# A change to a kernel

A Trainium2 kernel in raw Bass. Each change is traced through the code before it is run; then its result is given, and at the end why.

## The inputs

From the reference program:

~~~python
kernel_name = 'mk_early_fusion_embed_d1_tok_img512_r4_f5a298'
~~~

The reference program's inputs, by name, type and shape:

~~~text
x: float32 [64, 3, 224, 224]
x_txt: int32 [64, 128]
L0_tok_W: float32 [128, 2352]
L0_tok_b: float32 [128]
L0_tok_class_token: float32 [1, 128]
L0_tok_pos_embed: float32 [65, 128]
L0_txt_W: float32 [128, 5]
L0_txt_b: float32 [128]
L0_attn_w_qkv: float32 [384, 128]
L0_attn_w_proj: float32 [128, 128]
L0_attn_b_proj: float32 [128]
L0_ffn_gate_Wk: float32 [128, 128]
L0_ffn_gate_bk: float32 [128]
L0_ffn_expert_queries: float32 [8, 128]
L0_ffn_Wqkv: float32 [8, 384, 128]
L0_ffn_bqkv: float32 [8, 384]
L0_ffn_Wo: float32 [8, 128, 128]
L0_ffn_bo: float32 [8, 128]
L0_ffn_g1: float32 [8, 128]
L0_ffn_be1: float32 [8, 128]
L0_ffn_W1: float32 [8, 512, 128]
L0_ffn_bf1: float32 [8, 512]
L0_ffn_W2: float32 [8, 128, 512]
L0_ffn_bf2: float32 [8, 128]
L0_ffn_g2: float32 [8, 128]
L0_ffn_be2: float32 [8, 128]
~~~

## The kernel

This version passes the check below. Parts that the changes do not touch are left out, as marked.

~~~python
from contextlib import ExitStack
import concourse.bass as bass
from concourse import mybir
F32 = mybir.dt.float32
F16 = mybir.dt.float16
BF16 = mybir.dt.bfloat16
I32 = mybir.dt.int32
ALU = mybir.AluOpType
ACT = mybir.ActivationFunctionType
AX = mybir.AxisListType.X
B = 64
D = 128
H = 8
DH = D // H
NP = 64
NCLS = 5
SEQT = 128
SEQ = 1 + NP + SEQT
NT = 1 + NP + NCLS
NTP = NT + 1
T0 = 1 + NP
SEGS = 64
SEGL = -(-SEQ // SEGS)
TOPK = 4
NSENT = 8 - TOPK
RW = SEGS + NSENT
UB = 8
NU = B // UB
UC = UB * NT
HC = UC // 2
RP = 112
RT = H * NT // RP
QC = H * NT + 128 - RP
E = 8
F = 512
FCH = F // D
KP = 112
KJ = 3 * 28 * 28 // KP
SCALE = DH ** -0.5
LN_EXP = "natural_log_exp_and_others"
EPS = 1e-5
NSTEP = UB + 3
WITHIN = {6: 1}
NPART = 3
CONST = dict(C=D, J=D, I=D, mask=H * NT, A=SEGS, tcol=NTP, M4=SEGS, MT=NTP, tval=1)
SHARED = dict(wq=D, wk=D, wv=D, wp=D, gwk=D, eq=E, be2=D, pos=1 + NP, txtw=NCLS,
              bp=1, tokb=1, cls=1, txtb=1, gbk=1)
EATT = dict(wq=D, wk=D, wv=D, bq=1, bk=1, bv=1)
EFFN = dict(wo=D, w1=F, w2=F, pick=D, bo=1, g1=1, be1=1, bf1=FCH, bf2=1, g2=1)
def columns(block):
    at, out = 0, {}
    for name, n in block.items():
        out[name] = (at, at + n)
        at += n
    return out, at
CCOL, CW = columns(CONST)
SCOL, SW = columns(SHARED)
ACOL, AW = columns(EATT)
FCOL, FW = columns(EFFN)
def build(nc, x_in, xt_in, xr_in, const_in, shared_in, tokw_in, eatt_in, effn_in, out):
    with ExitStack() as ctx:
        def sb(name, shape, dt=F32):
            return ctx.enter_context(nc.sbuf_tensor(name, shape, dt))
        def sem(name):
            return ctx.enter_context(nc.semaphore(name))
# ... lines 66 to 89 left out
        xn = sb("xn", [128, UC])
        sq = sb("sq", [128, UC])
        sqf = sb("sqf", [128, UC])
        rs = sb("rs", [128, UC])
        rsf = sb("rsf", [128, UC])
# ... lines 95 to 118 left out
        cwo = sb("cwo", [128, D + 1])
        pick16 = sb("pick16", [NPART * E, D], BF16)
# ... lines 121 to 123 left out
        x1 = sb("x1", [128, UC])
        g = sb("g", [128, 2, UC])
        acc = sb("acc", [128, UC])
        gate = sb("gate", [RP, 6, RT, E])
# ... lines 128 to 134 left out
        gate_t16 = sb("gate_t16", [NPART * E, UC], BF16)
        htok = sb("htok", [NT, UB, D])
        outtext = sb("outtext", [SEQT, UB, D])
        pA = ctx.enter_context(nc.psum_tensor("pA", [128, 2, 512], F32))
        pB = ctx.enter_context(nc.psum_tensor("pB", [128, 2, 512], F32))
        pS = ctx.enter_context(nc.psum_tensor("pS", [128, 2, 512], F32))
        pP = ctx.enter_context(nc.psum_tensor("pP", [128, 2, 512], F32))
        PTL = 4
        PR0 = 256
        pAu, pBu = pA[:, :, 0:HC], pB[:, :, 0:HC]
        CREDIT = 3
# ... lines 146 to 153 left out
        s_eatt = [sem(f"s_eatt{i}") for i in range(2)]
        s_effn = [sem(f"s_effn{i}") for i in range(2)]
# ... lines 156 to 165 left out
             "g_max", "g_exp", "g_gate", "g_gt", "g_gte", "g_b2", "g_acc", "o_t", "o_te", "o_x", "o_xe", "o_st"))
        (a_q, a_k, a_qf, a_kf, a_qh, a_kh, a_ql, a_kl, a_v, a_ve,
         f_wo, f_y, f_c1, f_sq1, f_v1, f_r1, f_z, f_x1, f_h2, f_y2, f_c2, f_sq2, f_v2, f_r2, f_g, f_rg, f_t, f_acc,
         a_bv, f_cw, f_cwe, f_pick) = (
            sem(n) for n in (
                "a_q", "a_k", "a_qf", "a_kf", "a_qh", "a_kh", "a_ql", "a_kl", "a_v", "a_ve",
                "f_wo", "f_y", "f_c1", "f_sq1", "f_v1", "f_r1", "f_z", "f_x1", "f_h2", "f_y2", "f_c2", "f_sq2",
                "f_v2", "f_r2", "f_g", "f_rg", "f_t", "f_acc", "a_bv", "f_cw", "f_cwe", "f_pick"))
        f_w1 = [[sem(f"f_w1_{i}_{k}") for k in range(2)] for i in range(FCH)]
        f_ge = [[sem(f"f_ge_{i}_{k}") for k in range(2)] for i in range(FCH)]
        f_l1, f_l2, n1_l, n2_l = (sem(n) for n in ("f_l1", "f_l2", "n1_l", "n2_l"))
# ... lines 177 to 180 left out
        u_chain = sem("u_chain")
        def cc(name, p=128, a=0, b=None):
            lo, hi = CCOL[name]
            return const[0:p, lo + a:(hi if b is None else lo + b)]
        def sc(name, p=128, a=0, b=None):
            lo, hi = SCOL[name]
            return shared[0:p, lo + a:(hi if b is None else lo + b)]
        def ea(par, name, a=0, b=None):
            lo, hi = ACOL[name]
            return eatt[par][:, lo + a:(hi if b is None else lo + b)]
        def ef(par, name, a=0, b=None, p=128):
            lo, hi = FCOL[name]
            return effn[par][0:p, lo + a:(hi if b is None else lo + b)]
        def halves(t):
            return t.rearrange("p (k c) -> p k c", k=2)
# ... lines 196 to 208 left out
                def load_att(e):
                    sp.wait_ge(a_kf, u * 8 + max(e - 1, 0))
                    sp.wait_ge(a_ve, u * 8 + max(e - 1, 0))
                    sp.dma_start(eatt[e % 2][:, :], eatt_in[e]).then_inc(s_eatt[e % 2], 16)
# ... lines 213 to 232 left out
        def _(pe):
            mm = nc.tensor.matmul
            def over_halves(psum, lhsT, rhs, start=True, stop=True):
                for k in range(2):
                    last = mm(psum[:, k, 0:HC], lhsT, halves(rhs)[:, k], start=start, stop=stop)
                return last
            def weigh_values(N, b, par):
                img = b % UB
                pe.wait_ge(pt_main, N + b + 1 + CREDIT)
                pe.wait_ge(pt_rest, N + b + 1 + CREDIT)
                pe.wait_ge(ctx_ready, N + b + CREDIT)
                for h in range(H):
                    s = 32 * (h // 2)
                    v = vtok[par][:, img * H // 2 + h // 2, 32 * (h % 2):32 * (h % 2) + 32]
                    last = mm(pP[s:s + 32, 1, 0:NT], v, probs_t[:, b % 2, h * NT:(h + 1) * NT],
                              start=(h % 2 == 0), stop=(h % 2 == 1), tile_position=(0, s))
                last.then_inc(ctx_done, 1)
            def transpose_probs(N, b):
                pe.wait_ge(norm_ready, N + b + 1 + CREDIT)
                pe.wait_ge(pt_main, N + b + CREDIT)
                pe.wait_ge(pt_rest, N + b + CREDIT)
                pe.wait_ge(ctx_ready, N + b - 1 + CREDIT)
                for j in reversed(range(RT)):
                    o = pP[0:NT, 0, j * RP:(j + 1) * RP] if j < PTL else pP[0:NT, 1, PR0:PR0 + RP]
                    last = nc.tensor.transpose(o, probs[0:RP, b % 4, j, 0:NT], cc("I", RP, 0, RP))
                last.then_inc(pt_done, 1)
            def scores(N, b, par):
                pe.wait_ge(qx_ready, N + b + 1 + CREDIT)
                pe.wait_ge(qxl_ready, N + b + 1 + CREDIT)
                pe.wait_ge(max_ready, N + b - 1 + CREDIT)
                mm(pS[:, b % 2, 0:RT * NT], ones16[0:3, :], lnn[:, b:b + 1, :].broadcast_to((3, RT, NT)), start=True, stop=False,
                   skip_group_check=True)
                for j in range(RT):
                    o = pS[:, b % 2, j * NT:(j + 1) * NT]
                    rows = slice(j * RP, j * RP + 128)
                    cols = slice(b * NT, (b + 1) * NT)
                    mm(o, qxh[:, b % 2, rows], kh[:, par, cols], start=False, stop=False, skip_group_check=True)
                    mm(o, qxh[:, b % 2, rows], kl[:, par, cols], start=False, stop=False, skip_group_check=True)
                    last = mm(o, qxl[:, b % 2, rows], kh[:, par, cols], start=False, stop=True, skip_group_check=True)
                last.then_inc(scores_done, 1)
            def project_qk(par):
                over_halves(pA, ea(par, "wq"), xn[:, :]).then_inc(a_q, 1)
                over_halves(pB, ea(par, "wk"), xn[:, :]).then_inc(a_k, 1)
            def project_v(par):
                for b in range(UB):
                    last = mm(pA[0:NT, b // 4, (b % 4) * D:(b % 4 + 1) * D], xn[:, b * NT:(b + 1) * NT], ea(par, "wv"),
                              start=True, stop=True)
                last.then_inc(a_v, 1)
            def gate_rows(G):
                pe.wait_ge(f_l2, G)
                pe.wait_ge(f_pick, G)
                over_halves(pB, pick16[:, :], gate_t16[:, :]).then_inc(f_g, 1)
            def body(N, G, par, next_weights, ffn_weights, att=True, closing=True):
                ffn = ffn_weights is not None
                def attend(i):
                    if att:
                        scores(N, i, par)
                    if (-3 if ffn else 0) <= i - 3 < (UB if att else 0):
                        weigh_values(N, i - 3, par if i >= 3 else 1 - par)
                    if (-2 if ffn else 0) <= i - 2 < (UB if att else 0):
                        transpose_probs(N, i - 2)
                if att:
                    pe.wait_ge(a_kl, G + 1)
                    pe.wait_ge(a_kh, G + 1)
                    pe.wait_ge(a_ve, G + 1)
                for i in range(UB):
                    if not (ffn and i in WITHIN):
                        attend(i)
                    if i == 0 and closing:
                        gate_rows(G - 1)
                    if i == 1:
                        if ffn:
                            pe.wait_ge(s_effn[1 - par], ffn_weights)
                            pe.wait_ge(f_t, G - 1)
                            mm(pA[:, 0, HC:HC + D], ef(1 - par, "wo"), cc("C"), start=True, stop=True)
                            mm(pA[:, 0, HC + D:HC + D + 1], cc("C"), ef(1 - par, "bo"), start=True, stop=True).then_inc(f_cw, 1)
                        if next_weights is not None:
                            pe.wait_ge(s_eatt[1 - par], next_weights)
                            project_qk(1 - par)
                    if i == 2 and next_weights is not None:
                        pe.wait_ge(a_qf, G + 2)
                        if ffn:
                            pe.wait_ge(f_cwe, G)
                        project_v(1 - par)
                    if not ffn:
                        continue
                    if i == 3:
                        pe.wait_ge(ctx_ready, N + CREDIT)
                        pe.wait_ge(f_cwe, G)
                        if next_weights is not None:
                            pe.wait_ge(a_kf, G + 2)
                        over_halves(pB, cwo[:, 0:D], cx[:, 1 - par, :, :].rearrange("p b t -> p (b t)")).then_inc(f_wo, 1)
                    elif i == 4:
                        pe.wait_ge(f_sq1, G)
                        if next_weights is not None:
                            pe.wait_ge(a_ve, G + 2)
                        over_halves(pA, cc("J"), sqf[:, :]).then_inc(f_v1, 1)
                    elif i == 5:
                        pe.wait_ge(f_x1, G)
                        for c in range(FCH + 1):
                            for hf in range(2):
# ... lines 334 to 340 left out
                                              start=(c == 1), stop=(c == FCH), skip_group_check=True)
                            if c >= 1:
                                last.then_inc(f_w2p[c - 1], 1)
                            if att and c in WITHIN.values():
                                attend([i for i in WITHIN if WITHIN[i] == c][0])
                    elif i == 6:
                        pe.wait_ge(f_y2, G)
                        over_halves(pA, cc("C"), y[:, :]).then_inc(f_c2, 1)
                    elif i == 7:
                        pe.wait_ge(f_sq2, G)
                        over_halves(pB, cc("J"), sqf[:, :]).then_inc(f_v2, 1)
                if not att:
                    gate_rows(G)
            pe.wait_ge(s_const, 16)
            pe.wait_ge(s_tokw, 16)
            pe.wait_ge(s_shared, 16)
            pe.wait_ge(s_init, 1)
            with pe.Fori(0, NU) as u:
                for hf in range(2):
                    pe.wait_ge(s_patch[hf], (u + 1) * 16)
                    if hf == 0:
                        pe.wait_ge(f_t, u * 8)
                        pe.wait_ge(o_te, u)
                    for j in range(KJ):
# ... lines 365 to 367 left out
                pe.wait_ge(o_xe, u)
                pe.wait_ge(f_rg, u * 8)
                for k in range(2):
                    last = mm(pB[0:SEGS, k, 0:4 * NTP], segof[:, :], onehot[:, 4 * k:4 * k + 4, :].rearrange("p b t -> p (b t)"),
# ... lines 372 to 401 left out
                NB = pe.snap(u * 72)
                LB = pe.snap(u * 8)
# ... lines 404 to 485 left out
        def _(act):
            def A(out_, in_, f, **kw):
                return nc.scalar.activation(out_, in_, f, **kw)
            def evac_probs(N, b):
                act.wait_ge(pt_done, N + b + 1 + CREDIT)
                act.wait_ge(ctx_done, N + b - 1 + CREDIT)
                A(probs_t[:, b % 2, 0:PTL * RP], pP[0:NT, 0, 0:PTL * RP], ACT.Copy).then_inc(pt_main, 1)
                A(probs_t[:, b % 2, PTL * RP:RT * RP], pP[0:NT, 1, PR0:PR0 + RP], ACT.Copy).then_inc(pt_rest, 1)
            def evac_ctx(N, b, par, bias=True, last=False):
                act.wait_ge(ctx_done, N + b + 1 + CREDIT)
                if not last:
                    act.wait_ge(pt_done, N + b + 2 + CREDIT)
                kw = dict(bias=bvc[:, par:par + 1]) if bias else {}
                A(cx[:, par, b % UB, :], pP[:, 1, 0:NT], ACT.Identity, **kw).then_inc(ctx_ready, 1)
            def exps(N, b):
                act.wait_ge(max_ready, N + b + 1 + CREDIT)
                p = probs[0:RP, b % 4, :, 0:NT]
                A(p, p, ACT.Exp).then_inc(exp_done, 1)
            def project_q(G, par):
                act.wait_ge(a_q, G + 1)
                A(halves(qf[:, :]), pAu, ACT.Identity, bias=ea(par, "bq"), scale=1.0).then_inc(a_qf, 1)
            def project_k(G, par):
                act.wait_ge(a_kf, G + 1)
                A(kh[:, par, :], kf[:, :], ACT.Copy).then_inc(a_kh, 1)
            def spread(par):
                return vtok[par][:, :, :].rearrange("p q (a d) -> p q a d", a=4)[:, :, 0:4:3, :]
            def project_v(N, G, par):
                act.wait_ge(ctx_ready, N + CREDIT)
                A(bvc[:, par:par + 1], ea(par, "bv"), ACT.Copy).then_inc(a_bv, 1)
                act.wait_ge(a_bv, G + 1)
                act.wait_ge(a_v, G + 1)
                A(spread(par), pA[0:NT, :, :].rearrange("p k (q a d) -> p (k q) a d", a=2, d=DH), ACT.Copy).then_inc(a_ve, 1)
            def rstd(psum, buf, v, l, r, n):
                act.wait_ge(v, n)
                A(halves(buf[:, :]), psum, ACT.Ln, bias=epsc[:, 0:1]).then_inc(l, 1)
                act.wait_ge(l, n)
                A(buf[:, :], buf[:, :], ACT.Exp, scale=-0.5).then_inc(r, 1)
            def body(N, G, par, next_weights, ffn_weights, att=True):
                ffn = ffn_weights is not None
                def evacs(i):
                    if (-2 if ffn else 0) <= i - 2 < (UB if att else 0):
                        evac_probs(N, i - 2)
                    if (-3 if ffn else 0) <= i - 3 < (UB if att else 0):
                        evac_ctx(N, i - 3, par if i >= 3 else 1 - par, last=(not att and i == 2))
                for i in range(UB):
                    if not (ffn and i in WITHIN):
                        evacs(i)
                    if ffn and i == 4:
                        act.wait_ge(f_y, G)
                        A(sqf[:, :], y[:, :], ACT.Square).then_inc(f_sq1, 1)
                    if ffn and i == 5:
                        rstd(pAu, rsf, f_v1, f_l1, f_r1, G)
                    if att:
                        exps(N, i)
                    if next_weights is not None:
                        if i == 1:
                            act.wait_ge(s_eatt[1 - par], next_weights)
                            project_q(G + 1, 1 - par)
                        elif i == 2:
                            project_k(G + 1, 1 - par)
                        elif i == 3:
                            project_v(N, G + 1, 1 - par)
                    if not ffn:
                        continue
                    if i == 5:
                        act.preload_act_table_set("gelu_and_others")
                        act.wait_ge(s_effn[1 - par], ffn_weights)
                        for c in range(FCH):
                            if c >= 2:
                                act.wait_ge(f_w2p[c - 2], G)
                            for hf in range(2):
                                act.wait_ge(f_w1[c][hf], G)
                                A(halves(g[:, c % 2, :])[:, hf], pA[:, hf, 0:HC], ACT.Gelu, bias=ef(1 - par, "bf1", c, c + 1))\
                                    .then_inc(f_ge[c][hf], 1)
                            if att and c in WITHIN.values():
                                evacs([i for i in WITHIN if WITHIN[i] == c][0])
                        act.wait_ge(f_w2p[FCH - 1], G)
                        A(halves(z[:, :]), pBu, ACT.Gelu, bias=ef(1 - par, "bf2")).then_inc(f_h2, 1)
                        act.preload_act_table_set(LN_EXP)
                    elif i == 6:
                        act.wait_ge(f_c2, G)
                        A(halves(sqf[:, :]), pAu, ACT.Square).then_inc(f_sq2, 1)
                    elif i == 7:
                        rstd(pBu, rsf, f_v2, f_l2, f_r2, G)
            for s in (exp_done, pt_rest, pt_main, ctx_ready):
                act.sem_inc(s, CREDIT)
            act.wait_ge(s_const, 16)
            act.wait_ge(s_init, 1)
            act.preload_act_table_set(LN_EXP)
            with act.Fori(0, NU) as u:
                act.wait_ge(u_ln, u + 1)
                A(lnw[:, 2, :], lnw[:, 1, :], ACT.Ln).then_inc(u_lne, 1)
                act.wait_ge(n1_c, u + 1)
                A(halves(sq[:, :]), pBu, ACT.Square).then_inc(n1_sq, 1)
                rstd(pAu, rs, n1_v, n1_l, n1_r, u + 1)
                act.wait_ge(l_kt, u + 1)
                A(ktok[:, :].rearrange("p (k c) -> p k c", k=2), pA[0:NT, :, :], ACT.Copy).then_inc(l_kte, 1)
                act.wait_ge(l_v, u + 1)
                A(spread(1), pA[0:NT, :, :].rearrange("p k (q a d) -> p (k q) a d", a=2, d=DH), ACT.Copy).then_inc(l_ve, 1)
                act.wait_ge(l_kc, u + 1)
                A(klm[:, :, NTP:NTP + SEGS], pB[:, 0, :].rearrange("p (b m) -> p b m", b=UB), ACT.Copy).then_inc(l_kce, 1)
                NB = act.snap(u * 72)
                LB = act.snap(u * 8)
# ... lines 589 to 602 left out
                act.wait_ge(n2_c, u + 1)
                A(halves(sq[:, :]), pBu, ACT.Square).then_inc(n2_sq, 1)
                rstd(pAu, rs, n2_v, n2_l, n2_r, u + 1)
                act.wait_ge(g_max, u + 1)
                A(gate[:, 1], gate[:, 0], ACT.Exp, scale=float(D) ** -0.5).then_inc(g_exp, 1)
                act.wait_ge(s_eatt[0], u * 64 + 16)
                G = act.snap(u * 8)
                project_q(G, 0)
                project_k(G, 0)
                project_v(act.snap(u * 72 + 8), G, 0)
                body(act.snap(u * 72 + 8), act.snap(u * 8), 0, act.snap(u * 64 + 16), None)
                body(act.snap(u * 72 + 16), act.snap(u * 8 + 1), 1, act.snap(u * 64 + 32), act.snap(u * 64 + 16))
                with act.Fori(0, 2) as t:
                    body(act.snap(u * 72 + 24 + t * 16), act.snap(u * 8 + 2 + t * 2), 0,
                         act.snap(u * 64 + t * 16 + 32), act.snap(u * 64 + t * 16 + 16))
# ... lines 618 to 623 left out
                act.wait_ge(s_out, u * 32)
                A(htok[:, :, :].rearrange("p (k b) d -> p k (b d)", k=2), pA[0:NT, :, :], ACT.Copy).then_inc(o_te, 1)
        @block.gpsimd
        def _(pool):
# ... lines 628 to 630 left out
            def norm(N, b, w):
                pool.wait_ge(rden_ready, N + b + 1 + CREDIT)
                p = probs[0:RP, b % 4, :, 0:w]
                nc.gpsimd.tensor_tensor(p, p, rden[0:RP, b % 4, :, None].broadcast_to((RP, RT, w)), ALU.mult).then_inc(norm_ready, 1)
            def mask_low(N, b, par):
                pool.wait_ge(scores_done, N + b - 1 + CREDIT)
                c = b % UB * NT
                nc.gpsimd.tensor_tensor(qxl[:, b % 2, 0:H * NT].rearrange("p (h t) -> p h t", h=H), mask16[:, :, :],
                                        ql[:, par, c:c + NT][:, None, :].broadcast_to((128, H, NT)), ALU.mult).then_inc(qxl_ready, 1)
            def low_q(G, par):
                pool.wait_ge(a_qh, G + 1)
                nc.gpsimd.tensor_tensor(ql[:, par, :], qf[:, :], qh[:, par, :], ALU.subtract).then_inc(a_ql, 1)
            def low_k(G, par):
                pool.wait_ge(a_kh, G + 1)
                nc.gpsimd.tensor_tensor(kl[:, par, :], kf[:, :], kh[:, par, :], ALU.subtract).then_inc(a_kl, 1)
            def body(N, G, par, next_weights, ffn_weights, att=True):
                for i in range(UB if att else 1):
                    if att and i + 1 < UB:
                        mask_low(N, i + 1, par)
                    elif next_weights is not None:
                        pool.wait_ge(a_ql, G + 2)
                        mask_low(N, UB, 1 - par)
                    if i >= 1 or ffn_weights is not None:
                        norm(N, i - 1, NT)
                    if next_weights is not None:
                        if i == 3:
                            low_q(G + 1, 1 - par)
                        elif i == 4:
                            low_k(G + 1, 1 - par)
            with pool.Fori(0, NU) as u:
                NB = pool.snap(u * 72)
# ... lines 662 to 679 left out
        def _(dve):
            V = nc.vector
            for s in (qx_ready, scores_done, neg_ready, den_ready, max_ready, rden_ready, pt_done, ctx_done):
                dve.sem_inc(s, CREDIT)
            def bc(ap, dim, n):
                shape = list(ap.shape)
                shape[dim] = n
                return ap.broadcast_to(tuple(shape))
# ... lines 688 to 692 left out
                lambda: V.tensor_copy(segof[:, :], cc("A")),
# ... lines 694 to 717 left out
            def mask_high(N, b, par):
                dve.wait_ge(scores_done, N + b - 1 + CREDIT)
                c = b % UB * NT
                V.tensor_tensor(qxh[:, b % 2, 0:H * NT].rearrange("p (h t) -> p h t", h=H), mask16[:, :, :],
                                bc(qh[:, par, c:c + NT][:, None, :], 1, H), ALU.mult).then_inc(qx_ready, 1)
            def less_max(N, b):
                scores_b = pS[0:RP, b % 2, 0:RT * NT].rearrange("p (j t) -> p j t", j=RT)
                dve.wait_ge(scores_done, N + b + 1 + CREDIT)
                V.tensor_reduce(negmax[0:RP, b % 2, :], scores_b, AX, ALU.max, negate=True).then_inc(neg_ready, 1)
                dve.wait_ge(neg_ready, N + b + 1 + CREDIT)
                dve.wait_ge(pt_done, N + b - 2 + CREDIT)
                V.tensor_tensor(probs[0:RP, b % 4, :, 0:NT], scores_b, bc(negmax[0:RP, b % 2, :, None], 2, NT), ALU.add)\
                    .then_inc(max_ready, 1)
            def denominators(N, b):
                dve.wait_ge(exp_done, N + b + 1 + CREDIT)
                V.tensor_reduce(den[0:RP, b % 4, :], probs[0:RP, b % 4, :, 0:NT], AX, ALU.add).then_inc(den_ready, 1)
                dve.wait_ge(den_ready, N + b + 1 + CREDIT)
                dve.wait_ge(norm_ready, N + b - 2 + CREDIT)
                V.reciprocal(rden[0:RP, b % 4, :], den[0:RP, b % 4, :]).then_inc(rden_ready, 1)
            def project_q(G, par):
                dve.wait_ge(a_qf, G + 1)
                V.tensor_copy(qh[:, par, :], qf[:, :]).then_inc(a_qh, 1)
            def project_k(G, par):
                dve.wait_ge(a_k, G + 1)
                V.tensor_scalar(halves(kf[:, :]), pBu, ea(par, "bk"), None, ALU.add).then_inc(a_kf, 1)
            def add_expert(G, par):
                dve.wait_ge(f_g, G)
                dve.wait_ge(f_r2, G)
                V.tensor_tensor(halves(rsf[:, :]), pBu, halves(rsf[:, :]), ALU.mult).then_inc(f_rg, 1)
                dve.wait_ge(f_rg, G)
                V.tensor_tensor(halves(z[:, :]), pAu, halves(rsf[:, :]), ALU.mult).then_inc(f_t, 1)
                dve.wait_ge(f_t, G)
                V.scalar_tensor_tensor(acc[:, :], z[:, :], ef(par, "g2"), acc[:, :], ALU.mult, ALU.add).then_inc(f_acc, 1)
            def body(N, G, par, next_weights, ffn_weights, att=True, closing=True):
                ffn = ffn_weights is not None
                for i in range(UB):
                    if att and i + 1 < UB:
                        mask_high(N, i + 1, par)
                    elif att and next_weights is not None:
                        dve.wait_ge(a_qh, G + 2)
                        mask_high(N, UB, 1 - par)
                    if (att and i >= 1) or (i == 0 and ffn):
                        denominators(N, i - 1)
                    if i == 5 and ffn:
                        dve.wait_ge(f_r1, G)
                        V.tensor_tensor(z[:, :], y[:, :], rsf[:, :], ALU.mult).then_inc(f_z, 1)
                        dve.wait_ge(f_z, G)
                        V.tensor_scalar(x1[:, :], z[:, :], ef(1 - par, "g1"), ef(1 - par, "be1"), ALU.mult, ALU.add).then_inc(f_x1, 1)
                    if att:
                        less_max(N, i)
                    if i == 0 and closing:
                        add_expert(G - 1, par)
                    if i == 1:
                        if next_weights is not None:
                            dve.wait_ge(s_eatt[1 - par], next_weights)
                            project_k(G + 1, 1 - par)
                        if ffn:
                            dve.wait_ge(s_effn[1 - par], ffn_weights)
                            dve.wait_ge(f_cw, G)
                            if next_weights is not None:
                                dve.wait_ge(a_qf, G + 2)
                            V.tensor_copy(cwo[:, :], pA[:, 0, HC:HC + D + 1]).then_inc(f_cwe, 1)
                            V.tensor_copy(pick16[:, :], ef(1 - par, "pick", p=NPART * E)).then_inc(f_pick, 1)
                    elif i == 2 and next_weights is not None:
                        project_q(G + 1, 1 - par)
                    if not ffn:
                        continue
                    if i == 3:
                        dve.wait_ge(f_wo, G)
                        V.scalar_tensor_tensor(halves(y[:, :]), pBu, cwo[:, D:D + 1], halves(xn[:, :]), ALU.add, ALU.add).then_inc(f_y, 1)
                    elif i == 6:
                        dve.wait_ge(f_h2, G)
                        V.tensor_tensor(y[:, :], z[:, :], x1[:, :], ALU.add).then_inc(f_y2, 1)
                if not att:
                    add_expert(G, 1 - par)
            NLINK = 4
            NUCH = 19
            with dve.Fori(0, NU) as u:
                CH = dve.snap(u * NUCH)
                links = [0]
                def link(ins, own=False):
                    links[0] += 1
                    ins.then_inc(u_chain, 1)
                    dve.wait_ge(u_chain, CH + links[0])
                    if own:
                        dve.sem_inc(passed_dve, 1)
# ... lines 804 to 846 left out
                NB = dve.snap(u * 72)
                LB = dve.snap(u * 8)
                TB = dve.snap(u * (8 * NLINK))
                def mask_f(b):
                    dve.wait_ge(scores_done, NB + b - 1 + CREDIT)
                    V.tensor_tensor(qxf[:, b % 2, 0:H * NT].rearrange("p (h t) -> p h t", h=H),
                                    maskf[:, :, :],
                                    bc(qf[:, None, b * NT:(b + 1) * NT], 1, H), ALU.mult).then_inc(qx_ready, 1)
                mask_f(0)
                tl = [0]
                def tlink(ins, own=False):
                    tl[0] += 1
                    ins.then_inc(t_chain, 1)
                    dve.wait_ge(t_chain, TB + tl[0])
                    if own:
                        dve.sem_inc(passed_dve, 1)
                def choose(b):
                    dve.wait_ge(scores_done, NB + b + 1 + CREDIT)
                    dve.sem_inc(passed_dve, 1)
                    for j in range(RT):
                        last = V.max(top8[0:RP, j, :], pA[0:RP, b % 2, j * RW:(j + 1) * RW])
                    tlink(last, own=True)
                    for j in range(RT):
                        last = V.match_replace(routed[0:RP, j, :], top8[0:RP, j, :], pA[0:RP, b % 2, j * RW:(j + 1) * RW], -3e38)
                    tlink(last)
                    dve.wait_ge(l_selt, LB + b)
                    V.tensor_scalar(chosen[0:RP, :, :], routed[0:RP, :, 0:SEGS], -2e38, None, ALU.is_le).then_inc(l_sel, 1)
                def key_counts(b):
                    return pB[0:RP, 1, 0:RT * NTP].rearrange("p (j t) -> p j t", j=RT)
                def scores_of_chosen(b):
                    dve.wait_ge(l_w, LB + b + 1)
                    s = pS[0:RP, b % 2, 0:RT * NTP].rearrange("p (j t) -> p j t", j=RT)
                    tlink(V.tensor_scalar(pen[0:RP, :, :], key_counts(b), 0.0, -1e30, ALU.is_equal, ALU.mult))
                    tlink(V.tensor_tensor(pen[0:RP, :, :], pen[0:RP, :, :], s, ALU.add))
                    V.tensor_reduce(negmax[0:RP, b % 2, :], pen[0:RP, :, :], AX, ALU.max, negate=True).then_inc(neg_ready, 1)
                    dve.wait_ge(neg_ready, NB + b + 1 + CREDIT)
                    dve.wait_ge(pt_done, NB + b - 2 + CREDIT)
                    V.tensor_tensor(probs[0:RP, b % 4, :, :], pen[0:RP, :, :], bc(negmax[0:RP, b % 2, :, None], 2, NTP), ALU.add)\
                        .then_inc(l_sm, 1)
                def weigh(b):
                    p = probs[0:RP, b % 4, :, :]
                    dve.wait_ge(exp_done, NB + b + 1 + CREDIT)
                    V.tensor_tensor(p, p, key_counts(b), ALU.mult).then_inc(max_ready, 1)
                    dve.wait_ge(max_ready, NB + b + 1 + CREDIT)
                    V.tensor_reduce(den[0:RP, b % 4, :], p, AX, ALU.add).then_inc(den_ready, 1)
                    dve.wait_ge(den_ready, NB + b + 1 + CREDIT)
                    V.reciprocal(rden[0:RP, b % 4, :], den[0:RP, b % 4, :]).then_inc(rden_ready, 1)
# ... lines 894 to 948 left out
                G = dve.snap(u * 8)
# ... lines 950 to 966 left out
def kernel(**inputs):
# ... lines 968 to 972 left out
    def put(shape_cols, width, parts):
        blk = np.zeros((128, width), f32)
        for name, v in parts.items():
            lo, hi = shape_cols[name]
            v = np.asarray(v)
            blk[:v.shape[0], lo:hi] = v.reshape(v.shape[0], -1)
        return blk
    pos_of = np.arange(SEQT)
    seg_of = (T0 + pos_of) // SEGL
    A = np.zeros((SEQT, SEGS), f32)
    A[pos_of, seg_of] = 1
    M = np.zeros((NTP, SEGS), f32)
# ... lines 985 to 991 left out
    const = put(CCOL, CW, dict(
        C=np.eye(128, dtype=f32) - f32(1 / 128), J=np.full((128, 128), 1 / 128, f32), I=np.eye(128, dtype=f32),
        mask=np.repeat(mask, NT, axis=1), A=A, tcol=np.tile(tval, (128, 1)), M4=M / SEGL, MT=M.T, tval=tval[:, None]))
    wqkv = a["L0_attn_w_qkv"].reshape(3, D, D)
    shared = put(SCOL, SW, dict(
        wq=wqkv[0].T, wk=wqkv[1].T, wv=wqkv[2].T, wp=a["L0_attn_w_proj"].T, gwk=a["L0_ffn_gate_Wk"].T,
        eq=a["L0_ffn_expert_queries"].T, be2=np.tile(a["L0_ffn_be2"], (NPART, 1)), pos=a["L0_tok_pos_embed"].T, txtw=a["L0_txt_W"],
# ... lines 999 to 1004 left out
        eatt.append(put(ACOL, AW, dict(wq=w[0].T, wk=w[1].T, wv=w[2].T, bq=bqkv[0], bk=bqkv[1], bv=bqkv[2])))
        pick = np.zeros((NPART * E, D), f32)
# ... lines 1007 to 1017 left out
    args = [nc.dram_tensor(k, v.shape, mybir.dt.from_np(v.dtype), kind="ExternalInput").ap() for k, v in arrays.items()]
    args.append(nc.dram_tensor("out", (B, SEQ, D), F32, kind="ExternalOutput").ap())
# ... lines 1020 to 1023 left out
~~~

## The check

Each version is built for the chip and then run in the instruction-level simulator with its race detector on. The run must end, and the outputs must be finite and agree with the reference within bounds. A version can fail by a data race, a semaphore race, a deadlock, NaN or inf, wrong values, a read of memory that it has not written, or a refusal by the build. The simulator fills memory that was never written with NaN and refuses most reads of bytes that still belong to an earlier tile.

## Change 1, to the kernel above

~~~diff
--- before.py
+++ after.py
@@ -40,7 +40,10 @@
 LN_EXP = "natural_log_exp_and_others"
 EPS = 1e-5
 NSTEP = UB + 3
-WITHIN = {6: 1}
+PE_AT = dict(centre2=0, var2=2, gate=4, proj=5, v=7, wo=7, var1=10, hidden=13)
+ACT_AT = dict(sq2=1, rstd2=3, q=6, k=7, v=8, sq1=9, rstd1=12, hidden=13)
+DVE_AT = dict(add=5, k=5, cwo=6, q=7, y1=8, x1=12, y2=15)
+WITHIN = {7: 1}
 NPART = 3
 CONST = dict(C=D, J=D, I=D, mask=H * NT, A=SEGS, tcol=NTP, M4=SEGS, MT=NTP, tval=1)
 SHARED = dict(wq=D, wk=D, wv=D, wp=D, gwk=D, eq=E, be2=D, pos=1 + NP, txtw=NCLS,
@@ -166,11 +169,11 @@
              "g_max", "g_exp", "g_gate", "g_gt", "g_gte", "g_b2", "g_acc", "o_t", "o_te", "o_x", "o_xe", "o_st"))
         (a_q, a_k, a_qf, a_kf, a_qh, a_kh, a_ql, a_kl, a_v, a_ve,
          f_wo, f_y, f_c1, f_sq1, f_v1, f_r1, f_z, f_x1, f_h2, f_y2, f_c2, f_sq2, f_v2, f_r2, f_g, f_rg, f_t, f_acc,
-         a_bv, f_cw, f_cwe, f_pick) = (
+         a_bv, f_cw, f_cwe) = (
             sem(n) for n in (
                 "a_q", "a_k", "a_qf", "a_kf", "a_qh", "a_kh", "a_ql", "a_kl", "a_v", "a_ve",
                 "f_wo", "f_y", "f_c1", "f_sq1", "f_v1", "f_r1", "f_z", "f_x1", "f_h2", "f_y2", "f_c2", "f_sq2",
-                "f_v2", "f_r2", "f_g", "f_rg", "f_t", "f_acc", "a_bv", "f_cw", "f_cwe", "f_pick"))
+                "f_v2", "f_r2", "f_g", "f_rg", "f_t", "f_acc", "a_bv", "f_cw", "f_cwe"))
         f_w1 = [[sem(f"f_w1_{i}_{k}") for k in range(2)] for i in range(FCH)]
         f_ge = [[sem(f"f_ge_{i}_{k}") for k in range(2)] for i in range(FCH)]
         f_l1, f_l2, n1_l, n2_l = (sem(n) for n in ("f_l1", "f_l2", "n1_l", "n2_l"))
@@ -278,29 +281,23 @@
                     last = mm(pA[0:NT, b // 4, (b % 4) * D:(b % 4 + 1) * D], xn[:, b * NT:(b + 1) * NT], ea(par, "wv"),
                               start=True, stop=True)
                 last.then_inc(a_v, 1)
-            def gate_rows(G):
-                pe.wait_ge(f_l2, G)
-                pe.wait_ge(f_pick, G)
-                over_halves(pB, pick16[:, :], gate_t16[:, :]).then_inc(f_g, 1)
+            def closing_parts(G, at, AT):
+                if at == AT["centre2"]:
+                    pe.wait_ge(f_y2, G)
+                    over_halves(pA, cc("C"), y[:, :]).then_inc(f_c2, 1)
+                if at == AT["var2"]:
+                    pe.wait_ge(f_sq2, G)
+                    over_halves(pB, cc("J"), sqf[:, :]).then_inc(f_v2, 1)
+                if at == AT["gate"]:
+                    pe.wait_ge(f_l2, G)
+                    over_halves(pB, pick16[:, :], gate_t16[:, :]).then_inc(f_g, 1)
             def body(N, G, par, next_weights, ffn_weights, att=True, closing=True):
                 ffn = ffn_weights is not None
-                def attend(i):
-                    if att:
-                        scores(N, i, par)
-                    if (-3 if ffn else 0) <= i - 3 < (UB if att else 0):
-                        weigh_values(N, i - 3, par if i >= 3 else 1 - par)
-                    if (-2 if ffn else 0) <= i - 2 < (UB if att else 0):
-                        transpose_probs(N, i - 2)
-                if att:
-                    pe.wait_ge(a_kl, G + 1)
-                    pe.wait_ge(a_kh, G + 1)
-                    pe.wait_ge(a_ve, G + 1)
-                for i in range(UB):
-                    if not (ffn and i in WITHIN):
-                        attend(i)
-                    if i == 0 and closing:
-                        gate_rows(G - 1)
-                    if i == 1:
+                AT = PE_AT
+                def place(at):
+                    if closing:
+                        closing_parts(G - 1, at, AT)
+                    if at == AT["proj"]:
                         if ffn:
                             pe.wait_ge(s_effn[1 - par], ffn_weights)
                             pe.wait_ge(f_t, G - 1)
@@ -309,25 +306,25 @@
                         if next_weights is not None:
                             pe.wait_ge(s_eatt[1 - par], next_weights)
                             project_qk(1 - par)
-                    if i == 2 and next_weights is not None:
+                    if at == AT["v"] and next_weights is not None:
                         pe.wait_ge(a_qf, G + 2)
                         if ffn:
                             pe.wait_ge(f_cwe, G)
                         project_v(1 - par)
                     if not ffn:
-                        continue
-                    if i == 3:
+                        return
+                    if at == AT["wo"]:
                         pe.wait_ge(ctx_ready, N + CREDIT)
                         pe.wait_ge(f_cwe, G)
                         if next_weights is not None:
                             pe.wait_ge(a_kf, G + 2)
                         over_halves(pB, cwo[:, 0:D], cx[:, 1 - par, :, :].rearrange("p b t -> p (b t)")).then_inc(f_wo, 1)
-                    elif i == 4:
+                    if at == AT["var1"]:
                         pe.wait_ge(f_sq1, G)
                         if next_weights is not None:
                             pe.wait_ge(a_ve, G + 2)
                         over_halves(pA, cc("J"), sqf[:, :]).then_inc(f_v1, 1)
-                    elif i == 5:
+                    if at == AT["hidden"]:
                         pe.wait_ge(f_x1, G)
                         for c in range(FCH + 1):
                             for hf in range(2):
@@ -341,16 +338,30 @@
                                               start=(c == 1), stop=(c == FCH), skip_group_check=True)
                             if c >= 1:
                                 last.then_inc(f_w2p[c - 1], 1)
-                            if att and c in WITHIN.values():
-                                attend([i for i in WITHIN if WITHIN[i] == c][0])
-                    elif i == 6:
-                        pe.wait_ge(f_y2, G)
-                        over_halves(pA, cc("C"), y[:, :]).then_inc(f_c2, 1)
-                    elif i == 7:
-                        pe.wait_ge(f_sq2, G)
-                        over_halves(pB, cc("J"), sqf[:, :]).then_inc(f_v2, 1)
+                            for i in WITHIN:
+                                if att and WITHIN[i] == c:
+                                    scores(N, i, par)
+                                    images_before(i)
+                def images_before(i):
+                    if (-3 if ffn else 0) <= i - 3 < (UB if att else 0):
+                        weigh_values(N, i - 3, par if i >= 3 else 1 - par)
+                    if (-2 if ffn else 0) <= i - 2 < (UB if att else 0):
+                        transpose_probs(N, i - 2)
+                if att:
+                    pe.wait_ge(a_kl, G + 1)
+                    pe.wait_ge(a_kh, G + 1)
+                    pe.wait_ge(a_ve, G + 1)
+                for i in range(UB):
+                    here = not (ffn and i in WITHIN)
+                    if att and here:
+                        scores(N, i, par)
+                    place(2 * i)
+                    if here:
+                        images_before(i)
+                    place(2 * i + 1)
                 if not att:
-                    gate_rows(G)
+                    for at in range(2 * UB):
+                        closing_parts(G, at, AT)
             pe.wait_ge(s_const, 16)
             pe.wait_ge(s_tokw, 16)
             pe.wait_ge(s_shared, 16)
@@ -520,34 +531,39 @@
                 A(halves(buf[:, :]), psum, ACT.Ln, bias=epsc[:, 0:1]).then_inc(l, 1)
                 act.wait_ge(l, n)
                 A(buf[:, :], buf[:, :], ACT.Exp, scale=-0.5).then_inc(r, 1)
-            def body(N, G, par, next_weights, ffn_weights, att=True):
+            def closing_parts(G, at, AT):
+                if at == AT["sq2"]:
+                    act.wait_ge(f_c2, G)
+                    A(halves(sqf[:, :]), pAu, ACT.Square).then_inc(f_sq2, 1)
+                if at == AT["rstd2"]:
+                    rstd(pBu, rsf, f_v2, f_l2, f_r2, G)
+            def body(N, G, par, next_weights, ffn_weights, att=True, closing=True):
                 ffn = ffn_weights is not None
+                AT = ACT_AT
                 def evacs(i):
                     if (-2 if ffn else 0) <= i - 2 < (UB if att else 0):
                         evac_probs(N, i - 2)
                     if (-3 if ffn else 0) <= i - 3 < (UB if att else 0):
                         evac_ctx(N, i - 3, par if i >= 3 else 1 - par, last=(not att and i == 2))
-                for i in range(UB):
-                    if not (ffn and i in WITHIN):
-                        evacs(i)
-                    if ffn and i == 4:
+                def place(at):
+                    if closing:
+                        closing_parts(G - 1, at, AT)
+                    if next_weights is not None:
+                        if at == AT["q"]:
+                            act.wait_ge(s_eatt[1 - par], next_weights)
+                            project_q(G + 1, 1 - par)
+                        if at == AT["k"]:
+                            project_k(G + 1, 1 - par)
+                        if at == AT["v"]:
+                            project_v(N, G + 1, 1 - par)
+                    if not ffn:
+                        return
+                    if at == AT["sq1"]:
                         act.wait_ge(f_y, G)
                         A(sqf[:, :], y[:, :], ACT.Square).then_inc(f_sq1, 1)
-                    if ffn and i == 5:
+                    if at == AT["rstd1"]:
                         rstd(pAu, rsf, f_v1, f_l1, f_r1, G)
-                    if att:
-                        exps(N, i)
-                    if next_weights is not None:
-                        if i == 1:
-                            act.wait_ge(s_eatt[1 - par], next_weights)
-                            project_q(G + 1, 1 - par)
-                        elif i == 2:
-                            project_k(G + 1, 1 - par)
-                        elif i == 3:
-                            project_v(N, G + 1, 1 - par)
-                    if not ffn:
-                        continue
-                    if i == 5:
+                    if at == AT["hidden"]:
                         act.preload_act_table_set("gelu_and_others")
                         act.wait_ge(s_effn[1 - par], ffn_weights)
                         for c in range(FCH):
@@ -557,16 +573,22 @@
                                 act.wait_ge(f_w1[c][hf], G)
                                 A(halves(g[:, c % 2, :])[:, hf], pA[:, hf, 0:HC], ACT.Gelu, bias=ef(1 - par, "bf1", c, c + 1))\
                                     .then_inc(f_ge[c][hf], 1)
-                            if att and c in WITHIN.values():
-                                evacs([i for i in WITHIN if WITHIN[i] == c][0])
+                            for i in WITHIN:
+                                if att and WITHIN[i] == c:
+                                    evacs(i)
                         act.wait_ge(f_w2p[FCH - 1], G)
                         A(halves(z[:, :]), pBu, ACT.Gelu, bias=ef(1 - par, "bf2")).then_inc(f_h2, 1)
                         act.preload_act_table_set(LN_EXP)
-                    elif i == 6:
-                        act.wait_ge(f_c2, G)
-                        A(halves(sqf[:, :]), pAu, ACT.Square).then_inc(f_sq2, 1)
-                    elif i == 7:
-                        rstd(pBu, rsf, f_v2, f_l2, f_r2, G)
+                for i in range(UB):
+                    if not (ffn and i in WITHIN):
+                        evacs(i)
+                    place(2 * i)
+                    if att:
+                        exps(N, i)
+                    place(2 * i + 1)
+                if not att:
+                    for at in range(2 * UB):
+                        closing_parts(G, at, AT)
             for s in (exp_done, pt_rest, pt_main, ctx_ready):
                 act.sem_inc(s, CREDIT)
             act.wait_ge(s_const, 16)
@@ -610,8 +632,8 @@
                 project_q(G, 0)
                 project_k(G, 0)
                 project_v(act.snap(u * 72 + 8), G, 0)
-                body(act.snap(u * 72 + 8), act.snap(u * 8), 0, act.snap(u * 64 + 16), None)
-                body(act.snap(u * 72 + 16), act.snap(u * 8 + 1), 1, act.snap(u * 64 + 32), act.snap(u * 64 + 16))
+                body(act.snap(u * 72 + 8), act.snap(u * 8), 0, act.snap(u * 64 + 16), None, closing=False)
+                body(act.snap(u * 72 + 16), act.snap(u * 8 + 1), 1, act.snap(u * 64 + 32), act.snap(u * 64 + 16), closing=False)
                 with act.Fori(0, 2) as t:
                     body(act.snap(u * 72 + 24 + t * 16), act.snap(u * 8 + 2 + t * 2), 0,
                          act.snap(u * 64 + t * 16 + 32), act.snap(u * 64 + t * 16 + 16))
@@ -653,9 +675,9 @@
                     if i >= 1 or ffn_weights is not None:
                         norm(N, i - 1, NT)
                     if next_weights is not None:
-                        if i == 3:
+                        if i == 4:
                             low_q(G + 1, 1 - par)
-                        elif i == 4:
+                        elif i == 5:
                             low_k(G + 1, 1 - par)
             with pool.Fori(0, NU) as u:
                 NB = pool.snap(u * 72)
@@ -750,6 +772,35 @@
                 V.scalar_tensor_tensor(acc[:, :], z[:, :], ef(par, "g2"), acc[:, :], ALU.mult, ALU.add).then_inc(f_acc, 1)
             def body(N, G, par, next_weights, ffn_weights, att=True, closing=True):
                 ffn = ffn_weights is not None
+                AT = DVE_AT
+                def place(at):
+                    if closing and at == AT["add"]:
+                        add_expert(G - 1, par)
+                    if at == AT["k"] and next_weights is not None:
+                        dve.wait_ge(s_eatt[1 - par], next_weights)
+                        project_k(G + 1, 1 - par)
+                    if at == AT["cwo"] and ffn:
+                        dve.wait_ge(s_effn[1 - par], ffn_weights)
+                        dve.wait_ge(f_cw, G)
+                        if next_weights is not None:
+                            dve.wait_ge(a_qf, G + 2)
+                        V.tensor_copy(cwo[:, :], pA[:, 0, HC:HC + D + 1])
+                        V.tensor_copy(pick16[:, :], ef(1 - par, "pick", p=NPART * E)).then_inc(f_cwe, 1)
+                    if at == AT["q"] and next_weights is not None:
+                        project_q(G + 1, 1 - par)
+                    if not ffn:
+                        return
+                    if at == AT["y1"]:
+                        dve.wait_ge(f_wo, G)
+                        V.scalar_tensor_tensor(halves(y[:, :]), pBu, cwo[:, D:D + 1], halves(xn[:, :]), ALU.add, ALU.add).then_inc(f_y, 1)
+                    if at == AT["x1"]:
+                        dve.wait_ge(f_r1, G)
+                        V.tensor_tensor(z[:, :], y[:, :], rsf[:, :], ALU.mult).then_inc(f_z, 1)
+                        dve.wait_ge(f_z, G)
+                        V.tensor_scalar(x1[:, :], z[:, :], ef(1 - par, "g1"), ef(1 - par, "be1"), ALU.mult, ALU.add).then_inc(f_x1, 1)
+                    if at == AT["y2"]:
+                        dve.wait_ge(f_h2, G)
+                        V.tensor_tensor(y[:, :], z[:, :], x1[:, :], ALU.add).then_inc(f_y2, 1)
                 for i in range(UB):
                     if att and i + 1 < UB:
                         mask_high(N, i + 1, par)
@@ -758,36 +809,10 @@
                         mask_high(N, UB, 1 - par)
                     if (att and i >= 1) or (i == 0 and ffn):
                         denominators(N, i - 1)
-                    if i == 5 and ffn:
-                        dve.wait_ge(f_r1, G)
-                        V.tensor_tensor(z[:, :], y[:, :], rsf[:, :], ALU.mult).then_inc(f_z, 1)
-                        dve.wait_ge(f_z, G)
-                        V.tensor_scalar(x1[:, :], z[:, :], ef(1 - par, "g1"), ef(1 - par, "be1"), ALU.mult, ALU.add).then_inc(f_x1, 1)
+                    place(2 * i)
                     if att:
                         less_max(N, i)
-                    if i == 0 and closing:
-                        add_expert(G - 1, par)
-                    if i == 1:
-                        if next_weights is not None:
-                            dve.wait_ge(s_eatt[1 - par], next_weights)
-                            project_k(G + 1, 1 - par)
-                        if ffn:
-                            dve.wait_ge(s_effn[1 - par], ffn_weights)
-                            dve.wait_ge(f_cw, G)
-                            if next_weights is not None:
-                                dve.wait_ge(a_qf, G + 2)
-                            V.tensor_copy(cwo[:, :], pA[:, 0, HC:HC + D + 1]).then_inc(f_cwe, 1)
-                            V.tensor_copy(pick16[:, :], ef(1 - par, "pick", p=NPART * E)).then_inc(f_pick, 1)
-                    elif i == 2 and next_weights is not None:
-                        project_q(G + 1, 1 - par)
-                    if not ffn:
-                        continue
-                    if i == 3:
-                        dve.wait_ge(f_wo, G)
-                        V.scalar_tensor_tensor(halves(y[:, :]), pBu, cwo[:, D:D + 1], halves(xn[:, :]), ALU.add, ALU.add).then_inc(f_y, 1)
-                    elif i == 6:
-                        dve.wait_ge(f_h2, G)
-                        V.tensor_tensor(y[:, :], z[:, :], x1[:, :], ALU.add).then_inc(f_y2, 1)
+                    place(2 * i + 1)
                 if not att:
                     add_expert(G, 1 - par)
             NLINK = 4
~~~

### Trace

1. The diff in order.
- Constants: three placement tables PE_AT, ACT_AT and DVE_AT are added, and WITHIN goes from {6: 1} to {7: 1}.
- Semaphores: f_pick is gone from both lists.
- PE: `gate_rows` becomes `closing_parts` (centre2 on pA, var2 on pB, gate on pB). `attend` splits into `scores` and `images_before`. `place(2i)` falls between them and `place(2i+1)` after them.
- ACT: `closing_parts` (sq2, rstd2) and `place` are added. The first two bodies get `closing=False`.
- Pool: low_q moves from i=3 to 4, and low_k from 4 to 5.
- DVE: `place` is added, the cwo copy loses its increment, and the pick16 copy now increments f_cwe.

2. Names. The printed uses of f_pick were in `gate_rows` and the DVE copy, and both are gone. Lines 196-232 are partly left out, so a use there cannot be judged. On PE, `place` calls `images_before`, which is defined before the first call of `place`. All nested names resolve, and `place` binds its own `i`.

3. Does f_cwe still cover the cwo copy? `V.tensor_copy(cwo...)` has no increment; the next `V.tensor_copy(pick16...)` has `.then_inc(f_cwe, 1)`. The Trainium skill's PSUM page states VectorE's queue is strict FIFO. Its DRAIN account says the next op does not start until the pipe empties, with an exception for dependent reads that start early. The second copy reads effn and writes pick16, not cwo. `choose` uses the same form: several `V.max` reads of PSUM with only the last signalling. PE's `wait_ge(f_cwe, G)` in v and wo therefore follows both copies. DVE's own read of `cwo[:, D:D+1]` at y1 waits f_wo, which follows PE's f_cwe wait. The order closes.

4. Who orders pick16 for the gate? The gate for expert count G-1 runs in body G at place 4 and waits only f_l2. The write belongs to body G-1 at DVE place 6, and PE waited f_cwe there at place 7, earlier on its queue. For the overwrite, DVE `add` at 5 in body G waits f_g (G-1), and pick16 is rewritten at place 6. In body u*8+1 closing is False; the prior unit ended with `add_expert(G, 1 - par)`, which waited f_g.

5. Closing chain across bodies, middle trip G=4.
- Body 3's DVE place 15 gives f_y2=3, after f_h2 from ACT's last Gelu.
- Body 4 PE place 0 waits f_y2 at 3 and writes pA; every Gelu read of pA precedes f_h2.
- ACT place 1 does sq2 after exps(0). PE place 2 waits f_sq2 and writes pB, whose Gelu reader preceded f_h2.
- ACT place 3 reads pB and raises f_l2 then f_r2. PE place 4 waits f_l2 and writes pB for the gate.
- DVE place 5 waits f_g and f_r2, reads pB (f_rg), then pA (f_t).
- PE place 5 waits `f_t, G - 1` before its cwo matmuls and project_qk touch pA and pB.
No bank is rewritten before its reader has signalled.

6. Can places 0-5 deadlock with attention? exps(0) needs less_max(0), which needs scores(0) and pt_done N-2 before the credit. Transpose index 5 of the body before was issued in the hidden loop, so that count is met. ACT evacs(2) comes after place 3, while PE gate precedes images_before(2). PE place 5 follows transpose(0), which needs denominators(0) at DVE i=1 and norm(0) on Pool. None of these needs something later than place 5.

7. Places 5-8. PE issues proj at i=2. DVE k at 5 comes after add and waits a_k. ACT q at 6 comes after evacs(3), which wants weigh(0) and transpose(1) in PE's images_before(3); those need evac_probs(0) and norm(1), both earlier. DVE cwo at 6 waits f_cw and a_qf, and none of that PE work needs less_max(3). PE place 7 then has a_qf and f_cwe for v, and f_cwe, a_kf and ctx_ready N for wo. ctx_ready N comes from evac_ctx(-1) in evacs(2). ACT v at 8 follows a_v, and DVE y1 at 8 follows f_wo. The waits run forward.

8. Overwrites there. project_v fills all of pA after a_qf and f_cwe; var1 refills it after a_ve. wo refills pB after a_kf. ACT writes vtok[1-par] and bvc only after `ctx_ready, N`, so weigh(-1) and its evacuation are done. kh[1-par] is rewritten after a_kf, itself behind PE's a_k and so behind the old scores. kf is next rewritten behind PE's a_kl wait.

9. Pool. low_q at i=4 waits a_qh from DVE place 7 (i=3); low_k at i=5 waits a_kh from ACT place 7. mask_low(UB) at i=7 waits a_ql. The next write of qf is behind a_q, which is behind scores using qxl_ready, and so behind low_q. This closes.

10. FFN tail. y1 at 8, sq1 at 9 after exps(4), var1 at 10 after scores(5), rstd1 at 12 before exps(6), x1 at 12 before less_max(6), and hidden at 13. rstd1 follows evacs(6), whose transpose(4) comes before hidden on PE; that transpose needs norm(4), with denominators(4) at DVE i=5. No cycle.

11. WITHIN {7: 1}. PE reaches c=1 after w2 of chunk 0, then issues scores(7), weigh(4) and transpose(5). scores(7) needs mask_high(7), at DVE i=6 before x1, and max_ready to less_max(5). transpose(5) needs denominators(5), also before x1. ACT reaches evacs(7) after Gelu c=1, so PE's chunk is not starved. exps(7) comes after the LN_EXP table returns; evacuations inside use Copy and Identity, as at the old spot. Image order 6, 7, 0 remains, so the counters stay in order. Some of the hidden loop is left out; its printed waits agree.

12. Shared scratch. sqf: var2's read is ahead of wo, so ahead of f_y and sq1's write. y: centre2's read precedes f_wo, so y1's write is later. rsf: add's reads precede f_t, then the chain to f_v1 before rstd1 writes. z: acc's read is ahead of x1 on DVE, and the Gelu write follows f_x1 through f_w1.

13. Ends. Bodies 0 and 1 skip closing on ACT; PE and DVE already took a closing argument, though their calls are unseen. The last body (att=False) runs closing G-1 in its places, then closing G in a loop: PE centre2, var2, gate; ACT sq2, rstd2; DVE add_expert(G). Each counter rises once per expert, eight times in a unit, matching `f_t, u * 8`.

14. Forecast. No fault follows from the printed lines. The riskiest access is PE reading pick16 and cwo under one f_cwe; FIFO order on VectorE and the earlier PE wait close it. What remains is the unseen SP loads and call arguments. A pass is expected.

Verdict before the run: it passes the check (chance of passing: 85 in 100).

### Result

The version passed the check.

## Why change 1 passed

A near version deadlocked:

~~~text
DeadlockException: Deadlock detected!
simulate(): machine quiescent with 15 timeline(s) still parked — deadlock:
  Core 0: ACT waits for PE, PE waits for ACT.
  The program has branches, so an instruction said to be still to come may never run.
  Core 0: ACT is stuck at I-3646 (EventSemaphore, just before kernel.py:499): pt_done (Sem109) is 26 and must be >= 27. PE I-400 (Matmult, kernel.py:260) adds 1 on each pass of its loop, and PE is stuck in that loop at I-1568; 55 more instructions would add to it.
[cut]
~~~

From that version to this one:

~~~diff
--- before.py
+++ after.py
@@ -42,5 +42,5 @@
 NSTEP = UB + 3
 PE_AT = dict(centre2=0, var2=2, gate=4, proj=5, v=7, wo=7, var1=10, hidden=13)
-ACT_AT = dict(sq2=2, rstd2=3, q=6, k=7, v=8, sq1=9, rstd1=12, hidden=13)
+ACT_AT = dict(sq2=1, rstd2=3, q=6, k=7, v=8, sq1=9, rstd1=12, hidden=13)
 DVE_AT = dict(add=5, k=5, cwo=6, q=7, y1=8, x1=12, y2=15)
 WITHIN = {7: 1}
~~~

The riskiest spot is where squaring meets the lagging images at i = 1. PE runs `scores`, `place(2)` (var2: `pe.wait_ge(f_sq2, G)`), then `images_before(1)`, which issues transpose(-1). ACT runs `evacs(i)`, then `place(2 * i)`, `exps(N, i)`, `place(2 * i + 1)`.

With `sq2=2`, ACT must finish evacs(1), hence evac_probs(N, -1), before raising f_sq2. That evacuation waits pt_done >= N - 1 + 1 + 3 = N + 3, reached only by transpose(-1), which PE issues after its f_sq2 wait: a cycle. The message fits: 27 = N + 3 gives N = 24, the first body of the inner loop at u = 0, t = 0, the first that closes an expert on ACT; pt_done is 26, one transpose short. It does not name PE's wait; f_sq2 at var2 is likely.

With `sq2=1`, sq2 follows exps(0) and precedes evacs(1). Before it ACT needs only evacs(0), served by images_before(0), which PE issues before place 2, and exps(0), served by scores(0) and DVE's less_max(0). Then var2 runs and transpose(-1) follows. The rule, that an in-order queue must not, before raising a signal, wait for an item behind its partner's wait for that signal, comes from the code.

The trace in hindsight. The pass was reached through steps 5 and 6, but only partly. Step 5 puts sq2 "after exps(0)", yet neither tests it against evacs(1), whose pt_done wait of N + 3 is the near version's cycle; step 6 looks at evacs(2).

Step 3 is false in "an exception for dependent reads that start early": the skill's Vector page says any next op that is not held starts earlier. Its conclusion rests on queue order; the run showed no race between the cwo copy and f_cwe in the simulator, and the chip is not run.

Steps 2, 11 and 13 lean on left-out SP lines, hidden-loop lines and body calls; the pass settles those doubts for the simulator.

To carry over. When in-order queues are re-slotted by a placement table, check for each moved signal which waits now stand before it on its own queue, and whether what meets them lies behind the partner's wait for that signal, lagging images with negative indices included.
